# Aggregation phase of the first GNN layer: initialisation of the DRAM window table and the SBUF accumulator, and the placement of the matmul units within a round

A Trainium2 kernel in raw Bass, reviewed for correctness before it was run.

## The reference

~~~python
import numpy as np
import jax
import jax.numpy as jnp
def _softmax(x, axis=-1):
    return jax.nn.softmax(x, axis=axis)
def _gelu(x):
    return jax.nn.gelu(x, approximate=True)
def _silu(x):
    return jax.nn.silu(x)
def _sigmoid(x):
    return jax.nn.sigmoid(x)
def _layernorm(x, axis=-1, eps=1e-05):
    m = jnp.mean(x, axis=axis, keepdims=True)
    v = jnp.var(x, axis=axis, keepdims=True)
    return (x - m) / jnp.sqrt(v + eps)
def _scatter_add(tgt, idx, src, axis=0):
    return tgt.at[idx].add(src)
def _segment_sum(src, seg, n):
    return jax.ops.segment_sum(src, seg, n)
kernel_name = 'mk_gnn_preln_d2_gnn_r8_5e7029'
def setup_inputs(seed: int=0):
    np.random.seed(seed)
    _w = jnp.asarray
    def _rec_inputs():
        import jax
        import jax.numpy as jnp
        _gk = jax.random.key(seed)
        x = -0.0001006 + 1 * jax.random.normal(jax.random.fold_in(_gk, 1), (12500, 48), jnp.float32)
        src = jax.random.randint(jax.random.fold_in(_gk, 2), (400000,), 0, 12500, jnp.int32)
        dst = jax.random.randint(jax.random.fold_in(_gk, 3), (400000,), 0, 12500, jnp.int32)
        _o = jnp.argsort(dst, stable=True)
        src = src[_o]
        dst = dst[_o]
        edge_attr_16 = 0.000196303 + 1.00016 * jax.random.normal(jax.random.fold_in(_gk, 11), (400000, 16), jnp.float32)
        return (x, src, dst, edge_attr_16)
    x, src, dst, edge_attr_16 = _rec_inputs()
    def _L0_gnn_setup():
        import jax, jax.numpy as jnp
        import numpy as np
        N_NODES = 12500
        N_EDGES = 200000
        IN_F = 48
        OUT_F = 48
        key = jax.random.key(seed)
        k1, k2, k3, k4 = jax.random.split(key, 4)
        x = jax.random.normal(k1, (N_NODES, IN_F), dtype=jnp.float32)
        edge_index = jax.random.randint(k2, (2, N_EDGES), 0, N_NODES, dtype=jnp.int32)
        bound = 1.0 / np.sqrt(IN_F)
        W = jax.random.uniform(k3, (OUT_F, IN_F), minval=-bound, maxval=bound, dtype=jnp.float32)
        b = jax.random.uniform(k4, (OUT_F,), minval=-bound, maxval=bound, dtype=jnp.float32)
        return {'x': x, 'edge_index': edge_index, 'W': W, 'b': b}
    _L0_gnn_all = _L0_gnn_setup()
    _L0_gnn_in = {k: v for k, v in _L0_gnn_all.items() if k in ('W', 'b')}
    del _L0_gnn_all
    def _L1_gnn_setup():
        import jax, jax.numpy as jnp
        import numpy as np
        N_NODES = 12500
        N_EDGES = 200000
        N_FEAT = 48
        N_EDGE_FEAT = 16
        HIDDEN = 128
        key = jax.random.key(seed)
        ks = jax.random.split(key, 8)
        tot = 2 * N_FEAT + N_EDGE_FEAT
        s1 = 1.0 / np.sqrt(tot)
        s2 = 1.0 / np.sqrt(HIDDEN)
        return {'x': jax.random.normal(ks[0], (N_NODES, N_FEAT), dtype=jnp.float32), 'edge_index': jax.random.randint(ks[1], (2, N_EDGES), 0, N_NODES, dtype=jnp.int64), 'edge_feat': jax.random.normal(ks[2], (N_EDGES, N_EDGE_FEAT), dtype=jnp.float32), 'W1': jax.random.normal(ks[3], (tot, HIDDEN), dtype=jnp.float32) * s1, 'b1': jnp.zeros((HIDDEN,), dtype=jnp.float32), 'W2': jax.random.normal(ks[4], (HIDDEN, HIDDEN), dtype=jnp.float32) * s2, 'b2': jnp.zeros((HIDDEN,), dtype=jnp.float32), 'W3': jax.random.normal(ks[5], (HIDDEN, N_FEAT), dtype=jnp.float32) * s2, 'b3': jnp.zeros((N_FEAT,), dtype=jnp.float32)}
    _L1_gnn_all = _L1_gnn_setup()
    _L1_gnn_in = {k: v for k, v in _L1_gnn_all.items() if k in ('W1', 'b1', 'W2', 'b2', 'W3', 'b3')}
    del _L1_gnn_all
    return {'x': x, 'src': src, 'dst': dst, 'edge_attr_16': edge_attr_16, 'L0_gnn_W': _L0_gnn_in['W'], 'L0_gnn_b': _L0_gnn_in['b'], 'L1_gnn_W1': _L1_gnn_in['W1'], 'L1_gnn_b1': _L1_gnn_in['b1'], 'L1_gnn_W2': _L1_gnn_in['W2'], 'L1_gnn_b2': _L1_gnn_in['b2'], 'L1_gnn_W3': _L1_gnn_in['W3'], 'L1_gnn_b3': _L1_gnn_in['b3']}
def reference(x, src, dst, edge_attr_16, L0_gnn_W, L0_gnn_b, L1_gnn_W1, L1_gnn_b1, L1_gnn_W2, L1_gnn_b2, L1_gnn_W3, L1_gnn_b3):
    import jax
    import jax.numpy as jnp
    def _L0_gnn_ref(x, edge_index, W, b):
        import jax, jax.numpy as jnp
        import numpy as np
        N_NODES = 12500
        N_EDGES = 200000
        IN_F = 48
        OUT_F = 48
        row, col = (edge_index[0], edge_index[1])
        n = x.shape[0]
        deg = jnp.bincount(row, length=n).astype(x.dtype)
        deg_inv_sqrt = jnp.where(deg > 0, jax.lax.rsqrt(jnp.where(deg > 0, deg, 1.0)), 0.0)
        norm = deg_inv_sqrt[row] * deg_inv_sqrt[col]
        msg = norm[:, None] * x[col]
        agg = jax.ops.segment_sum(msg, row, num_segments=n)
        out = agg @ W.T + b
        return jax.nn.relu(out)
    def _L1_gnn_ref(x, edge_index, edge_feat, W1, b1, W2, b2, W3, b3):
        import jax, jax.numpy as jnp
        import numpy as np
        N_NODES = 12500
        N_EDGES = 200000
        N_FEAT = 48
        N_EDGE_FEAT = 16
        HIDDEN = 128
        source = edge_index[0]
        target = edge_index[1]
        edge = jnp.concatenate([x[source], x[target], edge_feat], axis=-1)
        h = jax.nn.relu(edge @ W1 + b1)
        h = jax.nn.relu(h @ W2 + b2)
        message = h @ W3 + b3
        n = x.shape[0]
        msum = jax.ops.segment_sum(message, target, num_segments=n)
        cnt = jax.ops.segment_sum(jnp.ones((target.shape[0],), dtype=x.dtype), target, num_segments=n)
        update = msum / jnp.maximum(cnt, 1.0)[:, None]
        return x + update
    edge_index = jnp.stack([src, dst])
    h = jnp.maximum(_layernorm(x, axis=-1), 0.0)
    x = x + _L0_gnn_ref(h, edge_index, L0_gnn_W, L0_gnn_b)
    h = jnp.maximum(_layernorm(x, axis=-1), 0.0)
    x = x + _L1_gnn_ref(h, edge_index, edge_attr_16, L1_gnn_W1, L1_gnn_b1, L1_gnn_W2, L1_gnn_b2, L1_gnn_W3, L1_gnn_b3)
    return x
_drawn_inputs = setup_inputs
def setup_inputs(seed=0):
    import zlib
    import numpy as np
    out = dict(_drawn_inputs(seed))
    spreads = {'L1_gnn_b1': (0.0, 0.338), 'L1_gnn_b2': (0.0, 0.1), 'L1_gnn_b3': (0.0, 0.1)}
    factors = {'edge_attr_16': 3.114}
    for name, (base, spread) in spreads.items():
        noise = np.random.default_rng([zlib.crc32(name.encode()), seed]).standard_normal(out[name].shape)
        drawn = base * np.exp(spread * noise) if base else spread * noise
        out[name] = jnp.asarray(drawn.astype(out[name].dtype))
    for name, factor in factors.items():
        out[name] = (out[name] * factor).astype(out[name].dtype)
    return out
~~~

## The kernel before

This version passed the check below.

Parts that the change does not touch are left out, as marked.

~~~python
from contextlib import ExitStack
import concourse.bass as bass
from concourse import mybir
P = 128
GROUP = 4
UNROLL = 4
DEPTH = 8
PLANES = 3
SPAN = 32
WIN_TILES = 2
WIN = 11
FOLD = 11
SEG = 1152
ROUND = 12
HALF = SEG // 2
PIECE = HALF // 2
READ = 4
PAD_NODE = 1 << 20
EPS = 1e-5
MOST = 16
STEP = 2.0 ** 9
ALU = mybir.AluOpType
ACT = mybir.ActivationFunctionType
AX = mybir.AxisListType
# ... lines 25 to 54 left out
def sweep(eng, windows, lag, body):
# ... lines 56 to 60 left out
    body(0, None, None, built(0), 0, 0)
    for lo, hi in ((1, min(lag, FOLD)), (FOLD, lag)):
        if hi - lo == 1:
            body(lo, None, None, ROUND, 0, lo // FOLD)
        elif hi > lo:
            with eng.Fori(lo, hi) as r:
                body(r, None, None, ROUND, 0, lo // FOLD)
    for sb in range(units // FOLD):
        u = sb * FOLD
        lo = 0
        while lo < FOLD:
            hi = lo + 1
            while 0 < lo and hi < FOLD and like(u + hi + lag) == like(u + lo + lag):
                hi += 1
            n, home = like(u + lo + lag)
            if hi - lo == 1:
                body(u + lo + lag, u + lo, lo, n, sb, home)
            else:
                with eng.Fori(lo, hi) as k:
                    body(eng.snap(k + (u + lag)), eng.snap(k + u), k, n, sb, home)
# ... lines 81 to 83 left out
def build_gnn(nc, x, src_col, dst_col, dst_row, edge_t, w0_t, b0, w1ab, w1c, b1, w2, b2, w3, b3, out):
    N, F = out.shape
    NB = x.shape[0] // P
    NP = NB * P
    NPP = NP + P
    TP = src_col.shape[1]
    NG = TP // GROUP
    W = GROUP * P
    WH = W // 2
    EF = edge_t.shape[0]
    H = w2.shape[0]
    CB = divisor(NB, 7)
    NK = NB // CB
    HG = divisor(NG, 7)
    CHUNKS = NG // HG
    PARTS = [(NB * n // 4, NB * (n + 1) // 4) for n in range(4)]
    SCANS = (NG - 1).bit_length()
    GP = divisor(NG, P)
    GK = NG // GP
    NW = TP // WIN_TILES
    WK = GK * GROUP // WIN_TILES
    WE = WIN_TILES * P
    ROWS = WIN * FOLD
    BLKS = SEG // P
    OUT_F = PLANES * F
    NS = -(-NW // (ROUND * FOLD))
    NWP = NS * ROUND * FOLD
    LAG = FOLD + 2
    assert FOLD * SEG >= NP and ROWS <= P and NW % 2 == 0 and NW >= LAG * ROUND and BLKS == 9
    assert NG % UNROLL == 0 and NG % DEPTH == 0 and NG >= 3 * DEPTH and H == P
    def dram(name, shape, dt):
        return nc.dram_tensor(name, shape, dt).ap()
    sum_tab = dram("sum_tab", [NPP, F], F32)
    a_tab = [dram(f"a_tab{k}", [NWP // 2 // READ // FOLD, P, FOLD, READ, HALF], U16) for k in range(2)]
    g_tab = dram("g_tab", [NPP, PLANES * F], BF16)
    p_tab = dram("p_tab", [NPP, H], F32)
# ... lines 120 to 125 left out
    with ExitStack() as whole:
        def sb(name, shape, dt, ctx=whole):
            return ctx.enter_context(nc.sbuf_tensor(name, shape, dt))
        def ps(name, shape, dt, ctx):
            return ctx.enter_context(nc.psum_tensor(name, shape, dt))
        def sem(name, ctx=whole):
            return ctx.enter_context(nc.semaphore(name))
        any_turn = sem("any_turn")
        dst_rel = sb("dst_rel", [P, TP], F32)
        x1 = sb("x1", [P, NB, F], F32)
        big = sb("big", [P, max(FOLD * BLKS * OUT_F, NPP)], F32)
        sched = sb("sched", [1, 3, NG], I32)
        extra_total = sb("extra_total", [1, 1], I32)
# ... lines 139 to 159 left out
        rows_b = sb("rows_b", [P, P, GROUP], BF16, keys)
        iota_r = sb("iota_r", [P, HALF], FP16, keys)
        out_acc = big[:, 0:FOLD * BLKS * OUT_F].rearrange("p (b f) -> p b f", f=OUT_F)
        seg_acc = big[:, 0:NPP]
        def linker(eng, chain):
            count = [0]
# ... lines 166 to 170 left out
        def center(dve, link, a, out_a, squares, st):
            nodes = [P, a.shape[1], F]
            link(dve.tensor_reduce(st, a, AX.X, ALU.add))
            link(dve.tensor_scalar(st, st, 1.0 / F, None, ALU.mult))
            link(dve.tensor_tensor(out_a, a, st.unsqueeze(2).to_broadcast(nodes), ALU.subtract))
            link(dve.tensor_tensor(squares, out_a, out_a, ALU.mult))
            link(dve.tensor_reduce(st, squares, AX.X, ALU.add))
# ... lines 178 to 191 left out
        def one_hots(dve, hot, dst, values=None):
            values = iota_b if values is None else values
            return dve.tensor_tensor(hot[:, :, :], values[:, :].unsqueeze(1).to_broadcast([P, GROUP, P]),
                                     dst.unsqueeze(2).to_broadcast([P, GROUP, P]), ALU.is_equal)
        def in_group(table, q):
            return table[:, bass.ds(q * GROUP, GROUP)]
        def each_tile(a):
            return [a[:, j * P:(j + 1) * P] for j in range(GROUP)]
        def transpose_hots(pe, out_ps, hot):
            for j, out_tile in enumerate(each_tile(out_ps)):
                last = pe.transpose(out_tile, hot[:, j, :], ident_b[:, :])
            return last
        with ExitStack() as ctx:
            src_i = sb("src_i", [P, TP], I32, ctx)
            assert TP >= max(2 * NW, 4 * NG) and 2 * NB * F + NW + TP <= big.shape[1]
            lo_b = sb("lo_b", [P, TP], BF16, ctx)
            hi_b = sb("hi_b", [P, TP], BF16, ctx)
# ... lines 209 to 211 left out
            NF = NB * F
            scratch = big[:, 0:NF].rearrange("p (b f) -> p b f", b=NB)
            zeros = big[:, 0:NF].bitcast(BF16)
            squares = big[:, NF:2 * NF].rearrange("p (b f) -> p b f", b=NB)
            seg_of = big[:, NF:NF + TP]
            g_planes = big[:, NF:NF + NF * PLANES // 2].bitcast(BF16).rearrange("p (b f) -> p b f", b=NB)
            row_view = big[0:GP, 2 * NF:2 * NF + GK * W].bitcast(I32).rearrange("p (k e) -> p k e", k=WK)
            base_w = big[:, 2 * NF:2 * NF + NW]
            fold_key = big[:, 2 * NF + NW:2 * NF + NW + TP]
            rel_b = hot_lo[1][0:GP, :, :, :].rearrange("p a b c -> p (a b c)")[:, 0:GK * W].rearrange(
                "p (k e) -> p k e", k=GK)
            base_col = big[:, NF + TP:NF + TP + NG]
            ext = sb("ext", [GP, 2, WK], F32, ctx)
            low_win = sb("low_win", [GP, WK], F32, ctx)
            low_row = sb("low_row", [GP, GK], F32, ctx)
            node_i = big[:, 2 * NF + NW + TP:2 * NF + NW + TP + 1].bitcast(I32)
            low_rows = sb("low_rows", [P, NS, ROUND], F32, ctx)
            row_of = [sb(f"row_of{k}", [P, 1], F32, ctx) for k in range(3)]
# ... lines 230 to 252 left out
            most_made = sem("most_made", ctx)
            most_read = sem("most_read", ctx)
            over_made = sem("over_made", ctx)
            ext_ready = sem("ext_ready", ctx)
            rel_ready = sem("rel_ready", ctx)
            rel_saved = sem("rel_saved", ctx)
            ext_saved = sem("ext_saved", ctx)
            ext_loaded = sem("ext_loaded", ctx)
            low_loaded = sem("low_loaded", ctx)
            zero_ready = sem("zero_ready", ctx)
            zeroed = sem("zeroed", ctx)
            g_ready = sem("g_ready", ctx)
            g_saved = sem("g_saved", ctx)
            ids_copied = sem("ids_copied", ctx)
            digits_ready = sem("digits_ready", ctx)
            digits_copied = sem("digits_copied", ctx)
            pow_ask = sem("pow_ask", ctx)
            pow_done = sem("pow_done", ctx)
            act_ready = sem("act_ready", ctx)
            chain = sem("chain", ctx)
            pool_chain = sem("pool_chain", ctx)
            GROUPS = ROUND // READ
            PIECES = NWP // 2 // READ // FOLD
            BLANK = [len([q for q in range(FOLD) if ((NS - 1) * FOLD + q) * ROUND + g * READ >= NW]) for g in range(GROUPS)]
            ZEROS = 2 + sum(BLANK) + 2 * FOLD
            assert NB % 2 == 0 and CHUNKS % 2 == 0 and NB <= CHUNKS <= P
            assert 0 < min(BLANK) and (NWP - NW) // 2 <= WK and READ * HALF <= 2 * NF and NW % READ == 0 and NS % 2 == 0
            block = ctx.enter_context(nc.Block())
            @block.sync
            def _(sp):
                sp.dma_start(row_view, dst_row.rearrange("(p k) (two e) -> p (k two) e", k=GK, two=2)).then_inc(row_loaded, 16)
                sp.dma_start(src_i[:, :], src_col).then_inc(loaded, 16)
                sp.dma_start(dst_i[:, :], dst_col).then_inc(loaded, 16)
                sp.dma_start(x1[:, :, :], x.rearrange("(b p) f -> p b f", p=P)).then_inc(x_loaded, 16)
                sp.wait_ge(ext_ready, 1)
                for k in range(2):
                    sp.dma_start(ext_tab[k:k + 1, 0:NW].rearrange("o (p k) -> p (o k)", k=WK),
                                 ext[:, k, :]).then_inc(ext_saved, 16)
                sp.dma_start(ext_tab[0:1, NW:NWP].rearrange("o (k w) -> o k w", k=2), ext[0:1, :, 0:(NWP - NW) // 2]).then_inc(ext_saved, 16)
                sp.wait_ge(ext_saved, 48)
                low_tab = ext_tab[0:1, :].rearrange("o (s q i) -> o q s i", q=FOLD, i=ROUND)
                for q in range(FOLD):
                    sp.dma_start(low_rows[q * WIN:(q + 1) * WIN, :, :], low_tab[:, q, :, :].to_broadcast([WIN, NS, ROUND])
                                 ).then_inc(low_loaded, 16)
                sp.wait_ge(digits_copied, 1)
                sp.dma_start(ext_bc, ext_tab[:, 0:NW].unsqueeze(0).to_broadcast([P, 2, NW])).then_inc(ext_loaded, 16)
                sp.wait_ge(rel_ready, 1)
                sp.dma_start(rel_row.rearrange("(p k) e -> p k e", k=GK), rel_b).then_inc(rel_saved, 16)
                sp.wait_ge(const_ready, 1)
                sp.dma_start(g_tab[NP:NPP, :], zero_b[:, 0:PLANES * F]).then_inc(g_saved, 16)
                sp.dma_start(q_tab[NP:NPP, :], zero_b[:, :]).then_inc(g_saved, 16)
                sp.dma_start(p_tab[NP:NPP, :], zero_b[:, 0:2 * H].bitcast(F32)).then_inc(g_saved, 16)
                for n, (a, z) in enumerate(PARTS):
                    sp.wait_ge(g_ready, n + 1)
                    sp.dma_start(node_view(g_tab)[:, a:z, :], g_planes[:, a:z, :]).then_inc(g_saved, 16)
                sp.wait_ge(rel_saved, 16)
                sp.wait_ge(g_saved, 48 + 16 * len(PARTS))
            @block.scalar
            def _(act):
                act.sem_inc(hist_kept, 4)
                act.wait_ge(loaded, 32)
                act.copy(key_r[:, :], src_i[:, :])
                act.copy(dst_rel[:, :], dst_i[:, :]).then_inc(ids_copied, 1)
                act.wait_ge(digits_ready, 1)
                act.copy(lo_b[:, :], dst_i[:, :])
                act.copy(hi_b[:, :], src_i[:, :]).then_inc(digits_copied, 1)
                act.wait_ge(zero_ready, 1)
                act.wait_ge(ext_loaded, 16)
                act.dma_start(node_view(sum_tab), scratch).then_inc(zeroed, 16)
                act.dma_start(sum_tab[NP:NPP, :], scratch[:, 0, :]).then_inc(zeroed, 16)
                for t in a_tab:
                    for a in range(FOLD):
                        act.dma_start(t[:, ROWS:P, a, :, :].rearrange("k r w e -> k r (w e)"),
                                      zeros[0:PIECES, 0:READ * HALF].bitcast(U16).unsqueeze(1).to_broadcast(
                                          [PIECES, P - ROWS, READ * HALF])).then_inc(zeroed, 16)
                for g, blank in enumerate(BLANK):
                    lost = blank * WIN
                    for z in range(ROWS - lost, ROWS, WIN):
                        rows = a_tab[1][PIECES - GROUPS + g, z:z + WIN, :, :, :]
                        act.dma_start(rows.rearrange("r a w e -> (r a) (w e)"), zeros[0:ROWS, 0:READ * HALF].bitcast(U16)
                                      ).then_inc(zeroed, 16)
                act.wait_ge(pow_done, 1)
                def keep_hist(n, k):
                    act.wait_ge(hot_used, n + 3)
                    act.activation(past_most[k][:, :], hist[k][:, :], ACT.Relu, bias=most_neg[:, 0:1],
                                   accum_out=chunk_most[:, bass.ds(n, 1)]).then_inc(hist_kept, 1)
                    act.wait_ge(hist_added, n + 1)
                    act.copy(hist_got[k][:, :], hist[k][:, :]).then_inc(hist_kept, 1)
                with act.Fori(0, NB // 2) as r:
                    for k in range(2):
                        at = act_in[:, bass.ds(r * 2 + k, 1), :].rearrange("p o f -> p (o f)")
                        act.activation(at, at, ACT.Relu, scale=stat[:, bass.ds(r * 2 + k, 1)]).then_inc(act_ready, 1)
                        keep_hist(r * 2 + k, k)
                if CHUNKS > NB:
                    with act.Fori(NB // 2, CHUNKS // 2) as r:
                        for k in range(2):
                            keep_hist(r * 2 + k, k)
                act.wait_ge(zeroed, ZEROS * 16)
            @block.gpsimd
            def _(pool):
                link = linker(pool, pool_chain)
                pool.memset(big[:, 0:NF], 0.0).then_inc(zero_ready, 1)
                def iota(dst, steps, base, by_partition):
                    return pool.iota(dst, steps, base=base, channel_multiplier=by_partition,
                                     allow_small_or_imprecise_dtypes=True)
                iota(iota_b[:, :], [[1, P]], 0, 0)
                iota(digits[:, :, :], [[1, P], [0, GROUP]], 0, 0)
                iota(iota_r[:, :], [[1, HALF]], 0, 0)
                pool.memset(rows_b[:, ROWS:P, :], -1.0)
                iota(rows_b[:, 0:ROWS, :], [[1, ROWS], [0, GROUP]], 0, 0)
                pool.memset(most_neg[:, :], -float(MOST))
                pool.sem_inc(hist_added, 2)
# ... lines 365 to 396 left out
            def _(pe):
                def count_chunk(n, k):
                    pe.wait_ge(hot_ready, n + 1)
                    pe.wait_ge(hist_kept, n * 2 + 2)
                    for c in range(HG):
                        for j in range(GROUP):
                            last = pe.matmul(hist[k][:, :], hot_lo[k][:, c, :, j], hot_hi[k][:, c, :, j],
                                             start=(c == 0 and j == 0), stop=(c == HG - 1 and j == GROUP - 1))
                    last.then_inc(hot_used, 1)
                pe.sem_inc(hot_used, 2)
# ... lines 407 to 416 left out
            def _(dve):
# ... lines 418 to 425 left out
                dve.tensor_tensor(rel_b, row_view.rearrange("p (k two) e -> p k (two e)", two=2),
                                  low_row[:, :].unsqueeze(2).to_broadcast([GP, GK, W]),
                                  ALU.subtract).then_inc(rel_ready, 1)
                dve.wait_ge(loaded, 32)
# ... lines 430 to 457 left out
                link(dve.tensor_tensor(fold_key.rearrange("p (w j) -> p w j", j=WIN_TILES),
                                       dst_rel[:, :].rearrange("p (w j) -> p w j", j=WIN_TILES),
                                       base_w.unsqueeze(2).to_broadcast([P, NW, WIN_TILES]), ALU.subtract))
                link(dve.scalar_tensor_tensor(fold_key, fold_key, float(FOLD), seg_of, ALU.mult, ALU.add))
                link(dve.tensor_scalar(key_l[:, :], fold_key, 1000.0, None, ALU.min))
                link(dve.tensor_scalar(seg_of, key_r[:, :], 0.5, -0.25, ALU.mult, ALU.add))
# ... lines 464 to 467 left out
                by_group = dst_rel[:, :].rearrange("p (g j) -> p g j", j=GROUP)
                link(dve.tensor_tensor(by_group, by_group, base_col[:, :].unsqueeze(2).to_broadcast([P, NG, GROUP]),
                                       ALU.subtract))
                def hot_chunk(n, k):
                    dve.wait_ge(hot_used, n + 1)
                    for hots, digit, width in ((hot_lo[k], lo_b, P), (hot_hi[k], hi_b, NB)):
                        shape = [P, HG, width, GROUP]
                        tiles = digit[:, bass.ds(n * HG * GROUP, HG * GROUP)].rearrange("p (g j) -> p g j", j=GROUP)
                        values = digits[:, 0:width, :].unsqueeze(1).to_broadcast(shape)
                        last = dve.tensor_tensor(hots[:, :, :, :], values, tiles.unsqueeze(2).to_broadcast(shape),
                                                 ALU.is_equal)
                    last.then_inc(hot_ready, 1)
# ... lines 480 to 483 left out
                link(dve.scalar_tensor_tensor(d_of, q_of, -float(WIN), p_of, ALU.mult, ALU.add))
                dve.wait_ge(low_loaded, 16 * FOLD)
                dve.tensor_scalar(gw_row[0:ROWS, :], low_rows[0:ROWS, :, :].rearrange("p s i -> p (s i)"),
                                  float(N - 1), row_of[2][0:ROWS, 0:1], ALU.min, ALU.add)
                link(dve.tensor_scalar(node_i[:, :], node_i[:, :], 9, None, ALU.logical_shift_right))
                link(dve.tensor_copy(node_id[:, :], node_i[:, :]))
# ... lines 490 to 498 left out
                dve.wait_ge(act_ready, NB)
                dve.wait_ge(zeroed, ZEROS * 16)
                for a, z in PARTS:
                    dve.tensor_scalar(deg_is[:, a:z], src_count[:, a:z], 1.0, None, ALU.max).then_inc(pow_ask, 1)
                dve.wait_ge(over_made, 1)
                by_chunk = key_l[:, :].rearrange("p (n t) -> p n t", n=CHUNKS)
                link(dve.scalar_tensor_tensor(by_chunk, over_ps[:, :].unsqueeze(2).to_broadcast([P, CHUNKS, HG * GROUP]),
                                              1000.0, by_chunk, ALU.mult, ALU.max))
                by_chunk = worst.rearrange("p (n g) -> p n g", n=CHUNKS)
                link(dve.tensor_tensor(by_chunk, by_chunk, over_ps[0:1, :].unsqueeze(2).to_broadcast([1, CHUNKS, HG]),
                                       ALU.max))
                link(dve.tensor_tensor(sched[:, 1, :], extra_f, worst, ALU.mult))
                for n, (a, z) in enumerate(PARTS):
                    dve.wait_ge(pow_done, n + 2)
                    link(dve.scalar_tensor_tensor(deg_is[:, a:z], src_count[:, a:z], 0.0, deg_is[:, a:z], ALU.is_gt,
                                                  ALU.mult))
                    part = scratch[:, a:z, :]
                    link(dve.tensor_tensor(part, act_in[:, a:z, :],
                                           deg_is[:, a:z].unsqueeze(2).to_broadcast([P, z - a, F]), ALU.mult))
                    for m in range(PLANES):
                        plane = g_planes[:, a:z, m * F:(m + 1) * F]
                        link(dve.tensor_copy(plane, part))
                        if m < PLANES - 1:
                            link(dve.tensor_tensor(part, part, plane, ALU.subtract))
                    dve.sem_inc(g_ready, 1)
        with ExitStack() as life:
            pair_l = [sb(f"pair_l{k}", [P, P, 2 * WIN_TILES], BF16, life) for k in range(3)]
            tile_r = [sb(f"tile_r{k}", [P, HALF], BF16, life) for k in range(4 * WIN_TILES)]
            stage = [sb(f"stage{k}", [P, READ, HALF], U16, life) for k in range(3)]
            a_got = sb("a_got", [P, ROUND, HALF], U16, life)
            gw = sb("gw", [P, 2, ROUND, OUT_F], BF16, life)
            scan = [sb(f"scan{k}", [1, NG], F32, life) for k in range(2)]
            count_f = sb("count_f", [1, NG], F32, life)
            a_ps = ps("a_ps", [P, 4, 512], F32, life)
            out_ps = ps("out_ps", [P, 3, 512], F32, life)
            with ExitStack() as ctx:
                acc_zero = sem("acc_zero", ctx)
                l_ready = sem("l_ready", ctx)
                r_ready = sem("r_ready", ctx)
                built = sem("built", ctx)
                kept = sem("kept", ctx)
                written = [sem(f"written{k}", ctx) for k in range(3)]
                gw_loaded = [sem(f"gw_loaded{k}", ctx) for k in range(2)]
                a_loaded = [sem(f"a_loaded{k}", ctx) for k in range(3)]
                unit_made = sem("unit_made", ctx)
                out_added = sem("out_added", ctx)
                scans = sem("scans", ctx)
                turn = any_turn
                block = ctx.enter_context(nc.Block())
                SHIFT = 3
                TURNS = 2 * ROUND
                PAIRS = ROUND // 2
                SB_WINDOWS = ROUND * FOLD
                assert NS % 2 == 0 and NWP // 2 >= LAG * ROUND
                a_rows = [t.rearrange("k r a w e -> k r a (w e)") for t in a_tab]
                a_runs = [t.rearrange("k r a w e -> k (r a) w e") for t in a_tab]
                GROUPS = ROUND // READ
                def saves_of(sb_index, k):
                    return len([r for r in range((sb_index + 1) * FOLD) if r * ROUND + k * READ < NW])
                @block.gpsimd
                def _(pool):
                    link = linker(pool, scans)
                    pool.memset(big[:, :], 0.0).then_inc(acc_zero, 1)
                    for k in range(NS):
                        if k > 1:
                            pool.wait_ge(unit_made, (k - 1) * SB_WINDOWS)
                        for i in range(ROUND):
                            at = k * ROUND + i
                            pool.indirect_dma_start(gw[0:ROWS, k % 2, i, :], None, g_tab,
                                                    bass.IndirectOffsetOnAxis(gw_row[0:ROWS, at:at + 1], 0)
                                                    ).then_inc(gw_loaded[k % 2], 16)
                    link(pool.tensor_copy(count_f[:, :], sched[:, 1, :]))
                    link(pool.tensor_copy(scan[0][:, :], sched[:, 1, :]))
                    for n in range(SCANS):
                        old, new, d = scan[n % 2], scan[1 - n % 2], 1 << n
                        link(pool.tensor_tensor(new[:, d:], old[:, d:], old[:, 0:NG - d], ALU.add))
                        link(pool.tensor_copy(new[:, 0:d], old[:, 0:d]))
                    scanned = scan[SCANS % 2]
                    link(pool.tensor_tensor(count_f[:, :], scanned[:, :], count_f[:, :], ALU.subtract))
                    link(pool.tensor_copy(sched[:, 2, :], count_f[:, :]))
                    link(pool.tensor_copy(extra_total[:, :], scanned[:, NG - 1:NG]))
                @block.sync
                def _(sp):
                    def save(r, k, home):
                        sp.wait_ge(kept, r * ROUND + READ * (k + 1))
                        sp.sem_inc(turn, 1)
                        group = home % (NS // 2) * GROUPS + k
                        to = a_runs[home // (NS // 2)][group, bass.ds(r * ROWS - home * (FOLD * ROWS), P), :, :]
                        sp.dma_start(to, stage[k][:, :, :]).then_inc(written[k], 16)
                    def load(u, seg, k, sb_index):
                        if not isinstance(u, int) or u > 0:
                            sp.wait_ge(unit_made, (u - 1) * ROUND + READ * (k + 1))
                            sp.sem_inc(turn, 1)
                        if isinstance(seg, int) and seg == 0:
                            sp.wait_ge(written[k], 16 * saves_of(sb_index, k))
                            sp.sem_inc(turn, 1)
                        group = sb_index % (NS // 2) * GROUPS + k
                        got = a_rows[sb_index // (NS // 2)][group, :, bass.ds(seg, 1), :].rearrange("r o e -> r (o e)")
                        sp.dma_start(a_got[:, READ * k:READ * (k + 1), :].rearrange("r j e -> r (j e)"), got
                                     ).then_inc(a_loaded[k], 16)
                    def body(r, u, seg, n, sb_index, home):
                        for k in range(GROUPS):
                            if READ * k < n:
                                save(r, k, home)
                            if u is not None:
# ... lines 604 to 606 left out
                def _(act):
                    def body(r, n):
                        for i in range(n):
                            k = i // READ
                            if i % READ == 0:
                                wait_past(act, written[k], r * 16)
                                act.sem_inc(turn, 1)
                            act.wait_ge(built, r * ROUND + i + 1)
                            act.copy(stage[k][:, i % READ, :].rearrange("p (h e) -> p h e", h=2),
                                     a_ps[:, 2 * (i % 2):2 * (i % 2) + 2, 0:PIECE]).then_inc(kept, 1)
                    body(0, ROUND)
# ... lines 618 to 621 left out
                def _(pe):
# ... lines 623 to 638 left out
                    def unit(u, seg, i, c, sb_index):
                        if i == 0:
                            wait_past(pe, out_added, u * 3 + (c - 2))
                            pe.sem_inc(turn, 1)
                        if i % READ == 0 and c == 0:
                            pe.wait_ge(a_loaded[i // READ], u * 16 + 16)
                            pe.sem_inc(turn, 1)
                            if i == 0 and isinstance(seg, int) and seg == 0:
                                pe.wait_ge(gw_loaded[sb_index % 2], (sb_index // 2 + 1) * (ROUND * 16))
                                pe.sem_inc(turn, 1)
                        for b in range(3):
                            last = pe.matmul(out_ps[:, c, b * OUT_F:(b + 1) * OUT_F],
                                             a_got[0:ROWS, i, :].bitcast(FP8)[:, (3 * c + b) * P:(3 * c + b + 1) * P], gw[0:ROWS, sb_index % 2, i, :],
                                             start=(i == 0 and b == 0), stop=(i == ROUND - 1),
                                             skip_group_check=True)
                        if c == 2:
                            last.then_inc(unit_made, 1)
                    def body(r, u, seg, n, sb_index, home):
                        for turn_of in range(TURNS):
                            if turn_of // 2 < n:
                                build(r, turn_of // 2, turn_of % 2)
                            if u is not None:
                                for k in range(3 * ROUND):
                                    if SHIFT + k * (TURNS - SHIFT) // (3 * ROUND) == turn_of:
                                        unit(u, seg, k // 3, k % 3, sb_index)
                    sweep(pe, NW, LAG, body)
                @block.vector
                def _(dve):
                    def one_hots_l(r, i):
                        pair = r * PAIRS + i // 2
                        wait_past(dve, built, pair * 2 - 4)
                        shape = [P, P, 2 * WIN_TILES]
                        key = key_l[:, bass.ds(pair * (2 * WIN_TILES), 2 * WIN_TILES)]
                        dve.tensor_tensor(pair_l[i // 2 % 3][:, :, :], rows_b[:, :, :],
                                          key.unsqueeze(1).to_broadcast(shape), ALU.is_equal).then_inc(l_ready, 1)
                    def one_hots_r(r, i):
                        wait_past(dve, built, r * ROUND + (i - 3))
                        dve.sem_inc(turn, 1)
                        for j in range(WIN_TILES):
                            t = (r * ROUND + i) * WIN_TILES + j
                            dve.tensor_scalar(tile_r[i % 4 * WIN_TILES + j][:, :], iota_r[:, :],
                                              key_r[:, bass.ds(t, 1)], key_w[:, bass.ds(t, 1)], ALU.is_equal,
                                              ALU.mult).then_inc(r_ready, 1)
                    def add_out(u, seg, later):
                        for c in range(3):
                            if c == 0:
                                dve.wait_ge(unit_made, u * ROUND + ROUND)
                                dve.sem_inc(turn, 1)
                            at = out_acc[:, bass.ds(seg * BLKS + 3 * c, 3), :]
                            if later:
                                dve.wait_ge(out_added, u * 3 + (c + 1 - 3 * FOLD))
                            elif isinstance(u, int) and u == 0:
                                dve.wait_ge(acc_zero, 1)
                            dve.tensor_tensor(at, at, out_ps[:, c, 0:3 * OUT_F].rearrange("p (b f) -> p b f", b=3),
                                              ALU.add).then_inc(out_added, 1)
                    def body(r, u, seg, n, sb_index, home):
                        for i in range(ROUND):
                            if i < n:
                                if i % 2 == 0:
                                    one_hots_l(r, i)
                                one_hots_r(r, i)
                            if i == 3 and u is not None:
                                add_out(u, seg, sb_index > 0)
                    sweep(dve, NW, LAG + 1, body)
        def find_same(dve, same, src_ps, src_x):
            return dve.tensor_tensor(same[:, :, :], src_ps[:, :].rearrange("p (j e) -> p j e", j=GROUP),
                                     src_x[:, :].unsqueeze(2).to_broadcast([P, GROUP, P]), ALU.is_equal)
        def find_dup(dve, junk, same, dup):
            for j in range(GROUP):
                last = dve.tensor_tensor_reduce(junk[:, j, :], same[:, j, :], below[:, :], 1.0, 0.0, ALU.mult,
                                                ALU.max, dup[:, j:j + 1])
            return last
        with ExitStack() as life:
            hot = sb("hot", [P, GROUP, P], BF16, life)
            hot_t = sb("hot_t", [P, W], BF16, life)
            g_win = sb("g_win", [P, PLANES * F], BF16, life)
            same = sb("same", [P, GROUP, P], F32, life)
            junk = sb("junk", [P, GROUP, P], F32, life)
            dup = sb("dup", [P, GROUP], F32, life)
# ... lines 718 to 733 left out
            with ExitStack() as ctx:
# ... lines 735 to 749 left out
                LOADS = 2
                STEPS = 7
                OFFSET = 0
# ... lines 753 to 796 left out
                def _(dve):
                    def extra(e, q, first, x):
# ... lines 799 to 809 left out
                        dve.tensor_scalar(hi_x[:, :], src_x[:, :], P.bit_length() - 1, None, ALU.logical_shift_right)
                        dve.tensor_scalar(far[:, :], in_group(key_l, q), float(ROWS), -float(PAD_NODE), ALU.is_lt,
                                          ALU.mult)
                        link(dve.tensor_scalar(x_dst[:, :], in_group(dst_rel, q), block_base[:, bass.ds(x, 1)],
# ... lines 814 to 851 left out
        with ExitStack() as ctx:
# ... lines 853 to 903 left out
            W_LOADS = 10
            SUMS = 3
            DEEP = 4
            def live(k):
                return not isinstance(k, int) or 0 <= k < NK
            def blocks(k):
                return bass.ds(k * CB, CB)
# ... lines 911 to 947 left out
            def _(pool):
                pool.memset(w1c_sb[:, :], 0.0).then_inc(w1c_zero, 1)
                def turn(k, s):
# ... lines 951 to 956 left out
                    if live(k - 2):
# ... lines 958 to 960 left out
                        at = x1[:, blocks(n), :]
                        pool.tensor_tensor(at, at, h_blk[s][:, :, :], ALU.add).then_inc(h_kept, 1)
                    if live(k):
                        pool.wait_ge(agg_ready, k + 1)
                        pool.sem_inc(turns_pool, 1)
                        at = out_acc[:, blocks(k), :]
                        pool.tensor_tensor(at, at, at, ALU.subtract).then_inc(acc_clear, 1)
                lagged(pool, NK, DEEP, turn)
                pool.wait_ge(h_kept, NK)
# ... lines 970 to 1033 left out
            def _(dve):
# ... lines 1035 to 1048 left out
                STEPS = 7
# ... lines 1050 to 1126 left out
        QR = PLANES * SPAN
        cnt_acc = sb("cnt_acc", [1, NPP], F32)
        with ExitStack() as life:
            PAIRS = DEPTH // 2
            PAIR_LOADS = 3
# ... lines 1132 to 1289 left out
            with ExitStack() as ctx:
# ... lines 1291 to 1305 left out
                LOADS = 3
                OFFSET = SPAN
# ... lines 1308 to 1474 left out
def kernel(**inputs):
# ... lines 1476 to 1481 left out
    args = [nc.dram_tensor(f"in_{k}", v.shape, mybir.dt.from_np(v.dtype), kind="ExternalInput").ap()
            for k, v in arrays.items()]
    out = nc.dram_tensor("out_0", inputs["x"].shape, F32, kind="ExternalOutput").ap()
# ... lines 1485 to 1488 left out
~~~

## The change

The change takes start-up work out of the first aggregation. The padding rows `ROWS:P` of `a_tab` are no longer zeroed, because the unit matmuls contract over `a_got[0:ROWS]` only. The accumulator `big` is no longer cleared, because the first super-block now copies its PSUM result into `out_acc` and later super-blocks add to it. `SHIFT` goes from 3 to 5, so each round's units start two turns later and the Vector engine has more time to drain `out_ps`.

~~~diff
--- before.py
+++ after.py
@@ -273,9 +273,9 @@
             pool_chain = sem("pool_chain", ctx)
             GROUPS = ROUND // READ
             PIECES = NWP // 2 // READ // FOLD
             BLANK = [len([q for q in range(FOLD) if ((NS - 1) * FOLD + q) * ROUND + g * READ >= NW]) for g in range(GROUPS)]
-            ZEROS = 2 + sum(BLANK) + 2 * FOLD
+            ZEROS = 2 + sum(BLANK)
             assert NB % 2 == 0 and CHUNKS % 2 == 0 and NB <= CHUNKS <= P
             assert 0 < min(BLANK) and (NWP - NW) // 2 <= WK and READ * HALF <= 2 * NF and NW % READ == 0 and NS % 2 == 0
             block = ctx.enter_context(nc.Block())
             @block.sync
@@ -319,13 +319,8 @@
                 act.wait_ge(zero_ready, 1)
                 act.wait_ge(ext_loaded, 16)
                 act.dma_start(node_view(sum_tab), scratch).then_inc(zeroed, 16)
                 act.dma_start(sum_tab[NP:NPP, :], scratch[:, 0, :]).then_inc(zeroed, 16)
-                for t in a_tab:
-                    for a in range(FOLD):
-                        act.dma_start(t[:, ROWS:P, a, :, :].rearrange("k r w e -> k r (w e)"),
-                                      zeros[0:PIECES, 0:READ * HALF].bitcast(U16).unsqueeze(1).to_broadcast(
-                                          [PIECES, P - ROWS, READ * HALF])).then_inc(zeroed, 16)
                 for g, blank in enumerate(BLANK):
                     lost = blank * WIN
                     for z in range(ROWS - lost, ROWS, WIN):
                         rows = a_tab[1][PIECES - GROUPS + g, z:z + WIN, :, :, :]
@@ -531,9 +526,8 @@
             count_f = sb("count_f", [1, NG], F32, life)
             a_ps = ps("a_ps", [P, 4, 512], F32, life)
             out_ps = ps("out_ps", [P, 3, 512], F32, life)
             with ExitStack() as ctx:
-                acc_zero = sem("acc_zero", ctx)
                 l_ready = sem("l_ready", ctx)
                 r_ready = sem("r_ready", ctx)
                 built = sem("built", ctx)
                 kept = sem("kept", ctx)
@@ -544,9 +538,9 @@
                 out_added = sem("out_added", ctx)
                 scans = sem("scans", ctx)
                 turn = any_turn
                 block = ctx.enter_context(nc.Block())
-                SHIFT = 3
+                SHIFT = 5
                 TURNS = 2 * ROUND
                 PAIRS = ROUND // 2
                 SB_WINDOWS = ROUND * FOLD
                 assert NS % 2 == 0 and NWP // 2 >= LAG * ROUND
@@ -557,9 +551,8 @@
                     return len([r for r in range((sb_index + 1) * FOLD) if r * ROUND + k * READ < NW])
                 @block.gpsimd
                 def _(pool):
                     link = linker(pool, scans)
-                    pool.memset(big[:, :], 0.0).then_inc(acc_zero, 1)
                     for k in range(NS):
                         if k > 1:
                             pool.wait_ge(unit_made, (k - 1) * SB_WINDOWS)
                         for i in range(ROUND):
@@ -686,12 +679,13 @@
                                 dve.sem_inc(turn, 1)
                             at = out_acc[:, bass.ds(seg * BLKS + 3 * c, 3), :]
                             if later:
                                 dve.wait_ge(out_added, u * 3 + (c + 1 - 3 * FOLD))
-                            elif isinstance(u, int) and u == 0:
-                                dve.wait_ge(acc_zero, 1)
-                            dve.tensor_tensor(at, at, out_ps[:, c, 0:3 * OUT_F].rearrange("p (b f) -> p b f", b=3),
-                                              ALU.add).then_inc(out_added, 1)
+                            made = out_ps[:, c, 0:3 * OUT_F].rearrange("p (b f) -> p b f", b=3)
+                            if later:
+                                dve.tensor_tensor(at, at, made, ALU.add).then_inc(out_added, 1)
+                            else:
+                                dve.tensor_copy(at, made).then_inc(out_added, 1)
                     def body(r, u, seg, n, sb_index, home):
                         for i in range(ROUND):
                             if i < n:
                                 if i % 2 == 0:
~~~

## The check

The check is the build for the chip, then a run in the instruction-level simulator with its race detector on. The run must end, and the outputs must be finite and agree with the reference within bounds. The ways it can end:

A. it passes
B. a data race: two accesses to the same memory (SBUF, PSUM or DRAM) that nothing orders, a PSUM bank conflict among them
C. a semaphore race: a wait that different increments can meet, or an increment or clear that is not ordered with a wait and can change what the wait sees
D. deadlock or hang: instructions wait on each other for ever, whether the build finds the cycle, the simulator stops, or the run times out
E. NaN or inf turns up in an output or on the way
F. wrong values: finite, but they differ from the reference by more than the check allows
G. a read of memory that was never written or still holds another tile's data, or an access out of bounds
H. the build refuses the kernel: no space, an operand or instruction that the hardware rules do not allow, or a check of the builder such as low-precision accumulation
I. the chip stops the program with an error

## The review, before the run

**Padding rows of `a_tab` (least trusted).** `load` still reads all 128 rows: `a_rows[...][group, :, bass.ds(seg, 1), :]`.
- Each save writes 128 runs starting at `r * ROWS`. For r = 0..10 of one home that covers runs 0..1337 of 1408.
- Rows 0..120 (runs 0..1330) are therefore complete. Row 121 gets seven runs, and the rest up to row 127 is now never written.
- Those bytes land in `a_got[121:128]`. The only visible reader is the matmul, which takes `a_got[0:ROWS, i, :]` against `gw[0:ROWS, ...]`, so they reach no arithmetic.
- The copy is U16 to U16, so a NaN fill is plain integer data. The copy would matter only if the simulator refuses a DMA whose source was never written.
- Reading 128 rows is sensible. By the Trainium skill's page "DMA: Bandwidth & Descriptors", a 128-partition transfer spreads over 16 engines, while 121 rows would spread over 11.

**Blank rounds.** In the last super-block, rounds beyond `NW` are never saved, and those rows lie below `ROWS`. The loop `for z in range(ROWS - lost, ROWS, WIN)` is kept. Each step zeroes 11 rows × 11 segments = 121 runs, one missing save.

**`zeroed` count.** There are two `sum_tab` DMAs, and each g issues `blank` DMAs. `ZEROS = 2 + sum(BLANK)` matches exactly. The waits on both ACT and DVE use `ZEROS * 16`.

**`big` without the memset.** NB = 98 gives NPP = 12672, and `FOLD * BLKS * OUT_F` = 11·9·144 = 14256, so `out_acc` is the whole of `big`.
- Super-block 0 visits seg 0..10 and c 0..2, three blocks each. That is 99 blocks, all overwritten by `dve.tensor_copy(at, made)`.
- The matmul output has 128 partitions, so every row is covered too.
- `later` is `sb_index > 0`, and `sweep` passes the unit's own super-block, so no add precedes its copy.

**Order of the first write to `big`.** The old Pool memset at the head of this block already relied on the preceding Block boundary against DVE and DMA users of `big`. The DVE copies rely on the same boundary. First-block DMAs out of `big` are awaited through `zeroed` and `g_saved`. No live key can sit in `big`, since the memset would have destroyed it.

**`acc_zero`.** Its increment, its wait and its allocation are all removed. The Pool scan chain does not count the memset, since it was not passed through `link`.

**`out_ps`.** DVE reads after `unit_made >= u * ROUND + ROUND`. PE rewrites bank c after `out_added` reaches u·3+c−2, which is the previous unit's drain of that bank. The copy increments `out_added` once per c, as the add did, so later waits keep their values. Copy and sum are both fp32, and 0 + x equals x.

**`SHIFT = 5`, coverage.** The turn is 5 + k·19//36. For k = 0..35 this runs from 5 to 23, so every unit is issued once within 24 turns.

**`SHIFT = 5`, deadlock.**
- PE first waits for the previous drain at turn 5, after building windows 0..2. DVE supplies windows 0..3 before `if i == 3 and u is not None`, so PE is not starved. That drain needs only units from PE's previous round.
- `load(u, ., 0)` needs unit i=3, c=2 (k=11), which moves from turn 9 to turn 10. Window 5 at turn 10 needs `kept` for window 3, still in `stage[0]`. Needing `stage[1]` starts at turn 12.
- `load(u, ., 1)` needs k=23, which moves from turn 16 to turn 17. Needing `stage[2]` starts at turn 20.
- SP's sweep line is not shown. The argument holds for a lag of LAG−1 and also for LAG−2. A lag of LAG would already have hung at `SHIFT = 3`.

**Other reuse.** `stage` is guarded by `written`, `a_got` by `unit_made`, `tile_r` and `pair_l` by `built`, and `gw` by `unit_made`. None of these waits changes.

**Build rules.** The copy is a PSUM fp32 to SBUF fp32 move of shape [P, 3, 144], which is legal on DVE.

Chances: A 0.77, B 0.04, C 0.01, D 0.03, E 0.03, F 0.02, G 0.08, H 0.01, I 0.01.
Forecast: A

## The result

The version read memory that it had not written, or went out of bounds.

~~~text
RuntimeError: Attempt to read data for DRAM tensor a_tab0 accessed memory that's partially uninitialized
~~~

## The repair

A later version passed the same check. Against the failing version:

~~~diff
--- before.py
+++ after.py
@@ -268,19 +268,19 @@
             digits_copied = sem("digits_copied", ctx)
             pow_ask = sem("pow_ask", ctx)
             pow_done = sem("pow_done", ctx)
             act_ready = sem("act_ready", ctx)
             chain = sem("chain", ctx)
             pool_chain = sem("pool_chain", ctx)
             GROUPS = ROUND // READ
             PIECES = NWP // 2 // READ // FOLD
             BLANK = [len([q for q in range(FOLD) if ((NS - 1) * FOLD + q) * ROUND + g * READ >= NW]) for g in range(GROUPS)]
-            ZEROS = 2 + sum(BLANK)
+            ZEROS = 2 + sum(BLANK) + 2 * FOLD
             assert NB % 2 == 0 and CHUNKS % 2 == 0 and NB <= CHUNKS <= P
             assert 0 < min(BLANK) and (NWP - NW) // 2 <= WK and READ * HALF <= 2 * NF and NW % READ == 0 and NS % 2 == 0
             block = ctx.enter_context(nc.Block())
             @block.sync
             def _(sp):
                 sp.dma_start(row_view, dst_row.rearrange("(p k) (two e) -> p (k two) e", k=GK, two=2)).then_inc(row_loaded, 16)
                 sp.dma_start(src_i[:, :], src_col).then_inc(loaded, 16)
                 sp.dma_start(dst_i[:, :], dst_col).then_inc(loaded, 16)
                 sp.dma_start(x1[:, :, :], x.rearrange("(b p) f -> p b f", p=P)).then_inc(x_loaded, 16)
@@ -292,63 +292,67 @@
                 sp.wait_ge(ext_saved, 48)
                 low_tab = ext_tab[0:1, :].rearrange("o (s q i) -> o q s i", q=FOLD, i=ROUND)
                 for q in range(FOLD):
                     sp.dma_start(low_rows[q * WIN:(q + 1) * WIN, :, :], low_tab[:, q, :, :].to_broadcast([WIN, NS, ROUND])
                                  ).then_inc(low_loaded, 16)
                 sp.wait_ge(digits_copied, 1)
                 sp.dma_start(ext_bc, ext_tab[:, 0:NW].unsqueeze(0).to_broadcast([P, 2, NW])).then_inc(ext_loaded, 16)
                 sp.wait_ge(rel_ready, 1)
                 sp.dma_start(rel_row.rearrange("(p k) e -> p k e", k=GK), rel_b).then_inc(rel_saved, 16)
+                sp.wait_ge(zero_ready, 1)
+                sp.dma_start(node_view(sum_tab), scratch).then_inc(zeroed, 16)
+                sp.dma_start(sum_tab[NP:NPP, :], scratch[:, 0, :]).then_inc(zeroed, 16)
+                for t in a_tab:
+                    for a in range(FOLD):
+                        sp.dma_start(t[:, ROWS:P, a, :, :].rearrange("k r w e -> k r (w e)"),
+                                      zeros[0:PIECES, 0:READ * HALF].bitcast(U16).unsqueeze(1).to_broadcast(
+                                          [PIECES, P - ROWS, READ * HALF])).then_inc(zeroed, 16)
+                for g, blank in enumerate(BLANK):
+                    lost = blank * WIN
+                    for z in range(ROWS - lost, ROWS, WIN):
+                        rows = a_tab[1][PIECES - GROUPS + g, z:z + WIN, :, :, :]
+                        sp.dma_start(rows.rearrange("r a w e -> (r a) (w e)"), zeros[0:ROWS, 0:READ * HALF].bitcast(U16)
+                                      ).then_inc(zeroed, 16)
                 sp.wait_ge(const_ready, 1)
                 sp.dma_start(g_tab[NP:NPP, :], zero_b[:, 0:PLANES * F]).then_inc(g_saved, 16)
                 sp.dma_start(q_tab[NP:NPP, :], zero_b[:, :]).then_inc(g_saved, 16)
                 sp.dma_start(p_tab[NP:NPP, :], zero_b[:, 0:2 * H].bitcast(F32)).then_inc(g_saved, 16)
                 for n, (a, z) in enumerate(PARTS):
                     sp.wait_ge(g_ready, n + 1)
                     sp.dma_start(node_view(g_tab)[:, a:z, :], g_planes[:, a:z, :]).then_inc(g_saved, 16)
+                sp.wait_ge(zeroed, ZEROS * 16)
                 sp.wait_ge(rel_saved, 16)
                 sp.wait_ge(g_saved, 48 + 16 * len(PARTS))
             @block.scalar
             def _(act):
                 act.sem_inc(hist_kept, 4)
                 act.wait_ge(loaded, 32)
                 act.copy(key_r[:, :], src_i[:, :])
                 act.copy(dst_rel[:, :], dst_i[:, :]).then_inc(ids_copied, 1)
                 act.wait_ge(digits_ready, 1)
                 act.copy(lo_b[:, :], dst_i[:, :])
                 act.copy(hi_b[:, :], src_i[:, :]).then_inc(digits_copied, 1)
-                act.wait_ge(zero_ready, 1)
-                act.wait_ge(ext_loaded, 16)
-                act.dma_start(node_view(sum_tab), scratch).then_inc(zeroed, 16)
-                act.dma_start(sum_tab[NP:NPP, :], scratch[:, 0, :]).then_inc(zeroed, 16)
-                for g, blank in enumerate(BLANK):
-                    lost = blank * WIN
-                    for z in range(ROWS - lost, ROWS, WIN):
-                        rows = a_tab[1][PIECES - GROUPS + g, z:z + WIN, :, :, :]
-                        act.dma_start(rows.rearrange("r a w e -> (r a) (w e)"), zeros[0:ROWS, 0:READ * HALF].bitcast(U16)
-                                      ).then_inc(zeroed, 16)
                 act.wait_ge(pow_done, 1)
                 def keep_hist(n, k):
                     act.wait_ge(hot_used, n + 3)
                     act.activation(past_most[k][:, :], hist[k][:, :], ACT.Relu, bias=most_neg[:, 0:1],
                                    accum_out=chunk_most[:, bass.ds(n, 1)]).then_inc(hist_kept, 1)
                     act.wait_ge(hist_added, n + 1)
                     act.copy(hist_got[k][:, :], hist[k][:, :]).then_inc(hist_kept, 1)
                 with act.Fori(0, NB // 2) as r:
                     for k in range(2):
                         at = act_in[:, bass.ds(r * 2 + k, 1), :].rearrange("p o f -> p (o f)")
                         act.activation(at, at, ACT.Relu, scale=stat[:, bass.ds(r * 2 + k, 1)]).then_inc(act_ready, 1)
                         keep_hist(r * 2 + k, k)
                 if CHUNKS > NB:
                     with act.Fori(NB // 2, CHUNKS // 2) as r:
                         for k in range(2):
                             keep_hist(r * 2 + k, k)
-                act.wait_ge(zeroed, ZEROS * 16)
             @block.gpsimd
             def _(pool):
                 link = linker(pool, pool_chain)
                 pool.memset(big[:, 0:NF], 0.0).then_inc(zero_ready, 1)
                 def iota(dst, steps, base, by_partition):
                     return pool.iota(dst, steps, base=base, channel_multiplier=by_partition,
                                      allow_small_or_imprecise_dtypes=True)
                 iota(iota_b[:, :], [[1, P]], 0, 0)
                 iota(digits[:, :, :], [[1, P], [0, GROUP]], 0, 0)
~~~

## Which parts matter

Each of these was run through the same check:

- the repair without its part at lines 308 to 308 (from `sp.wait_ge(rel_saved, 16)`) of the failing version: passed the check
- the repair without its part at lines 345 to 345 (from `act.wait_ge(zeroed, ZEROS * 16)`) of the failing version: passed the check
- only the part of the repair at lines 277 to 277 (from `ZEROS = 2 + sum(BLANK)`) of the failing version: deadlocked ("DeadlockException: Deadlock detected! / simulate(): machine quiescent with 16 timeline(s) still parked — deadlock: /   core 0 I-261: parked on SemWait { wait: SyncWait { sync_type: semaphore, id: 125, ant_name: Some("pow_ask"), wait_mode: sem_ge_imm, wait_value: Some(2), wait_reg: None }, receive_overhead_ns: 35 }")
- only the part of the repair at lines 301 to 301 (from `sp.wait_ge(const_ready, 1)`) of the failing version: failed with a data race ("RaceCondition: Single-core race (core 0) / WRITE(sum_tab) without proper synchronization with prior op WRITE(sum_tab) that updates zeroed to 16, but this WRITE only waited on zeroed >= 0. Both are SDMA packets (numbered per (queue, engine) ring, over the whole run, in the order their producers registered them): prior is packets on HWDGE queue of SP (qSPDynamicHW) engines 0,1,2,3,4,5,6,7,8,9,10,11,12,13,14,15 (#20 on engine 0); current is packets on HWDGE queue of Activation (qActDynamicHW) engines 0,1,2,3,4,5,6,7,8,9,10,11,12,13,14,15 (#0 on engine 0): d")
- only the part of the repair at lines 319 to 328 (from `act.wait_ge(zero_ready, 1)`) of the failing version: deadlocked ("DeadlockException: Deadlock detected! / simulate(): machine quiescent with 16 timeline(s) still parked — deadlock: /   core 0 I-253: parked on SemWait { wait: SyncWait { sync_type: semaphore, id: 125, ant_name: Some("pow_ask"), wait_mode: sem_ge_imm, wait_value: Some(2), wait_reg: None }, receive_overhead_ns: 35 }")
- the repair without its part at lines 277 to 277 (from `ZEROS = 2 + sum(BLANK)`) of the failing version: failed with a semaphore race ("SemaphoreRace: DVE (I-519) waits for semaphore $119 zeroed >= 96, which can be met by SP (I-77) (incremented it to 16), SP (I-78) (incremented it to 32), SP (I-79) (incremented it to 48), SP (I-80) (incremented it to 64), SP (I-81) (incremented it to 80), SP (I-82) (incremented it to 96) and also by SP (I-99) (incremented it to 368), SP (I-100) (incremented it to 384), SP (I-101) (incremented it to 400), SP (I-102) (incremented it to 416), SP (I-103) (incremented it to 432), SP (I-104) (incremented it to 448): on hardware the wait may pass after either.")

## Why

The fault is the removal of the 22 DMAs that zeroed `t[:, ROWS:P, a, :, :]`, while `load` still reads all 128 rows. The read `got = a_rows[sb_index // (NS // 2)][group, :, bass.ds(seg, 1), :]` has no `0:ROWS` on its row axis.

The saves do not cover those rows. In `a_runs` a run's index is row · 11 + segment. Save r of one home writes 128 runs from (r − home · 11) · 121. Over eleven saves a full home covers runs 0 to 1337. Runs 0 to 1330 are rows 0 to 120, complete. Runs 1331 to 1337 are row 121, segments 0 to 6. Rows 122 to 127 are never written, nor are segments 7 to 10 of row 121.

In super-block 0 the load of segment 0 waits for `16 * saves_of(sb_index, k)`, so all eleven saves of its group have landed. It still meets six unwritten rows among 128. Segments 7 to 10 meet seven. In super-block 0 the table is `a_tab[0]`, which gives the message "a_tab0 accessed memory that's partially uninitialized". The semaphores are sound: no later save of that home would write those rows.

The repair brings back the 22 DMAs, now issued from `sp`, and `+ 2 * FOLD` in `ZEROS`. The runs give the numbers. The failing count is 96 / 16 = 6, so `sum(BLANK)` is 4. The full count is 28, and the last increment goes to 448 = 28 · 16.

The three main parts of the repair belong together:
- With only the new `ZEROS`, `zeroed` stops at 96. `dve.wait_ge(zeroed, ZEROS * 16)` stands before the loop that increments `pow_ask`, so the wait for `pow_ask` >= 2 stays parked.
- With only the ACT lines deleted, no printed instruction increments `zeroed`, and DVE stops at the same wait, now for 96.
- With only the SP lines added, SP and ACT both write `sum_tab` unordered, which is a data race.
- Without the new `ZEROS`, the wait for 96 can be met early among 28 increments, which is a semaphore race.

The added `sp.wait_ge(zeroed, ZEROS * 16)` is not needed: the repair passed without it. Deleting ACT's own wait is not needed either: the repair passed with it kept. Moving the DMAs from ACT to SP is not what defines the rows. Restoring the deleted loop on ACT, with `+ 2 * FOLD` back in `ZEROS`, should do the same (not run). Reading only `0:ROWS` in `load`, into `0:ROWS` of `a_got`, should be another way (not run).

The removed `big` memset, the `dve.tensor_copy(at, made)` and `SHIFT = 5` stay in the passing version, so they are not the fault.

The repair defines the bytes. It changes no value that the printed arithmetic uses, because the unit matmul takes `a_got[0:ROWS, i, :]` against `gw[0:ROWS, ...]`. It therefore meets the simulator's rule rather than mending a visible numerical error.

## On a chip

In the printed code it would do no harm on a chip: the load would bring leftover DRAM bytes into rows within `a_got[121:128]`, and the unit matmul reads only `a_got[0:ROWS]`. This rests on the code alone, part of which is left out, and no chip run is shown.

## The review in hindsight

The review found the place and counted it correctly: "Row 121 gets seven runs, and the rest up to row 127 is now never written." It also named the condition for failure: "The copy would matter only if the simulator refuses a DMA whose source was never written." It left that condition open, gave G 0.08 and forecast A.

The statement "so they reach no arithmetic" holds in the printed code, but it was allowed to settle the forecast. The forecast took it as likely that a byte which is unused and never written may still be loaded, and treated unwritten DRAM as just a fill: "The copy is U16 to U16, so a NaN fill is plain integer data."

The printed code held the counter-evidence. The version that passed already contracted over `0:ROWS`, so the deleted zeroing could not have served the unit matmul. The one visible use of those 22 DMAs was to define the rows that `load` fetches. With the row axis of `got` unchanged, G deserved most of the weight.

Nothing in the passing repair, which keeps the other changes, contradicts the rest of the review's checks.

## What to carry to other kernels

When a change drops an initialisation, compare what is written with every DMA that reads the buffer, not only with the compute that uses the data. The simulator here refused a DRAM read that was only partly initialised, although no printed matmul used the missing rows. If the zeros had no arithmetic use before the change either, ask whether they existed to make a wide load defined. A completion count such as `ZEROS` has to move with its DMAs: too high deadlocked here, and too low gave a semaphore race.
